# A change to a kernel

A Trainium2 kernel in raw Bass. Each change is traced through the code before it is run; then its result is given, and at the end why.

## The inputs

From the reference program:

~~~python
kernel_name = 'mk_adaln_ffn_d1_seqx_r4_e36ea9'
~~~

The reference program's inputs, by name, type and shape:

~~~text
x: float32 [2, 1024, 256]
cond_512: float32 [2, 128]
L0_cond_W_dec: float32 [128, 7710]
L0_cond_b_dec: float32 [7710]
L0_cond_V: float32 [30, 256]
L0_ffn_w1: float32 [1024, 256]
L0_ffn_w2: float32 [256, 1024]
~~~

## The kernel

This version passes the check below. Parts that the changes do not touch are left out, as marked.

~~~python
import concourse.bass as bass
from concourse import mybir
# ... lines 3 to 8 stand in the diff
AXX = mybir.AxisListType.X
# ... lines 10 to 15 stand in the diff
BANK_RANKS = 15
LOAD_RANKS = ((0, 8), (8, 15), (15, 23), (23, 30))
def adaln_ffn(nc, x, x_tr, small, w_dec, w1_tr, w2_tr, out):
    B, S, D = x.shape
    TPB = S // P
    NT = B * TPB
    DC = D // P
    K = RANKS
    H = w1_tr.shape[2]
    HC = H // P
    HALF = H // 2
    NP = NT // 2
    NQD = NT // 4
    assert B == 2 and D == 2 * P and H == 8 * P and NT == 16
    BLOCKS = 4
# ... lines 31 to 37 stand in the diff
    ctx = ExitStack()
    with ctx:
        def sb(name, shape, dt=FP32):
            return ctx.enter_context(nc.sbuf_tensor(name, shape, dt))
        def pb(name, shape, dt=FP32):
            return ctx.enter_context(nc.psum_tensor(name, shape, dt))
        def sem(name):
# ... lines 45 to 51 stand in the diff
        h_pair = [w_dec_all[:, k * 2 * H:(k + 1) * 2 * H].rearrange("p (i h) -> p i h", i=2) for k in range(NH)]
        small_sb = sb("small_sb", [P, small.shape[1]])
        u_copies = sb("u_copies", [P, DC, K, 32])
        u_sb = sb("u_sb", [P, DC, K, B])
        u_last = sb("u_last", [P, B])
        warm = sb("warm", [P, 1])
# ... lines 58 to 75 stand in the diff
        y_q = [sb(f"y_q{k}", [P, 2, D]) for k in range(2)]
        yq_h = [sb(f"yq_h{k}", [P, 2, D], BF16) for k in range(2)]
        yq_t = sb("yq_t", [P, NP, 2, DC, P], BF16)
        y_inv = sb("y_inv", [P, AHEAD, 2])
        y_rcp = sb("y_rcp", [P, AHEAD, 2])
# ... lines 81 to 96 stand in the diff
        b_dec_last = small_sb[:, 32 + P:33 + P]
        v_sb = small_sb[:, 33 + P:33 + P + D]
        b_dec_sb = small_sb[:, 33 + P + D:].rearrange("p (a k) -> p a k", a=DC)
        ps_h = [pb(f"ps_h{k}", [P, 2, 512]) for k in range(2)]
        ps_y = pb("ps_y", [P, 2, 512])
        ps_o = pb("ps_o", [P, 512])
# ... lines 103 to 122 stand in the diff
        s_small = sem("small_loaded")
        s_wdec = [sem(f"w_dec_loaded{n}") for n in range(LOADS)]
        s_w1 = [sem(f"w1_loaded{a}") for a in range(DC)]
        s_w2 = [sem(f"w2_loaded{n}") for n in range(2)]
        s_xt = [sem(f"x_tr_loaded{n}") for n in range(4)]
        s_x = [sem(f"x_loaded{n}") for n in range(B)]
        s_warm = sem("warm_zeroed")
        s_warmh = sem("warm_h_zeroed")
# ... lines 131 to 136 stand in the diff
        s_uturn = sem("u_turned")
        s_usb = sem("u_ready")
        s_ulast = sem("u_bias_row_product")
        s_ulastc = sem("u_bias_row_ready")
        s_w1sum = sem("w1_magnitudes_summed")
        s_w2sum = sem("w2_magnitudes_summed")
        s_wtot = sem("weight_magnitudes_totalled")
# ... lines 144 to 154 stand in the diff
        y_max_ready = sem("y_max_ready")
        y_inv_ready = sem("y_inv_ready")
        y_rcp_ready = sem("y_rcp_ready")
# ... lines 158 to 163 left out
        mm1_done = sem("mm1_done")
        gelu_done = sem("gelu_done")
        pair_max_ready = sem("pair_max_ready")
        pair_inv_ready = sem("pair_inv_ready")
        pair_rcp_ready = sem("pair_rcp_ready")
        pair_c_ready = sem("pair_c_ready")
        h_max_ready = sem("h_max_ready")
        h_inv_ready = sem("h_inv_ready")
# ... lines 172 to 187 stand in the diff
        store_done = [sem(f"store_done{k}") for k in range(NO)]
        def place(n):
            return n // TPB, n % TPB
        def yqt_count(p):
            return 16 * (p // 2)
        def c1_of(n):
            p, i = n // 2, n % 2
            return c1[:, p, i:i + 1] if p < AHEAD else pair_c[:, p - AHEAD, i:i + 1]
        def c2_of(n):
            return pair_c[:, n // 2, 2 + n % 2:3 + n % 2] if n < SINGLE else c2[:, n:n + 1]
        block = ctx.enter_context(nc.Block())
        @block.sync
        def _(sp):
            def load_wdec(n):
                sp.dma_start(w_dec_all[:, starts[n]:starts[n + 1]], w_dec[:, starts[n]:starts[n + 1]]).then_inc(s_wdec[n], 16)
            def load_xt(n0, n1, done):
                sp.dma_start(x_t[:, n0:n1, :, :], x_tr[:, n0:n1, :, :]).then_inc(done, 16)
            def load_x(b, t0, t1, done):
                sp.dma_start(x_sb[:, b, t0:t1, :], x_v[:, b, t0:t1, :]).then_inc(done, 16)
            def transpose_yq(p):
                sp.wait_ge(yqh_ready, p - 1)
# ... lines 209 to 216 stand in the diff
            def store(n0, n1):
                b, t = place(n0)
                p, i = n0 // 2, n0 % 2
                sp.wait_ge(out_ready, n1)
                sp.dma_start(out_v[:, b, t:t + n1 - n0, :], o_sb[p % NO][:, i:i + n1 - n0, :]).then_inc(store_done[p % NO], 16)
            for a in range(DC):
                sp.dma_start(w1_sb[:, a, :], w1_tr[:, a, :]).then_inc(s_w1[a], 16)
# ... lines 224 to 228 left out
            for n in range(2):
                part = slice(n * HC // 2, (n + 1) * HC // 2)
                sp.dma_start(w2_sb[:, part, :], w2_tr[:, part, :]).then_inc(s_w2[n], 16)
            load_xt(4, 8, s_xt[2])
            load_xt(8, NT, s_xt[3])
            for b in range(B):
# ... lines 235 to 250 stand in the diff
            for k in range(NO):
                sp.wait_ge(store_done[k], 16 * (NP // NO + (1 if k == (NP - 1) % NO else 0)))
        @block.gpsimd
        def _(pool):
            pool.memset(warm_h[:, :], 0.0).then_inc(s_warmh, 1)
            pool.memset(ones[:, :], 1.0).then_inc(s_ones, 1)
            pool.memset(warm[:, :], 0.0).then_inc(s_warm, 1)
            pool.memset(ident[:, :], 0.0).then_inc(s_ident0, 1)
            pool.wait_ge(s_ident0, 1)
            pool.affine_select(out=ident[:, :], in_=ident[:, :], compare_op=ALU.not_equal, fill=1.0, base=0,
# ... lines 261 to 276 stand in the diff
                    pool.wait_ge(yqt_landed[p % 2], yqt_count(p - 2))
# ... lines 278 to 288 stand in the diff
            def quantise_h(n):
                if n < SINGLE:
# ... lines 291 to 329 stand in the diff
            def product_u(n):
                a, h = n // 4, n % 4 // 2
                k0, k1 = (32 * (k - h * BANK_RANKS) for k in LOAD_RANKS[n % 4])
                pe.wait_ge(s_wdec[n], 16)
                for q in range(BLOCKS):
                    last = nc.tensor.matmul(ps_u[a][32 * q:32 * q + 32, h, k0:k1], mu, w_dec_sb[n][:, q, :],
                                            start=True, stop=True)
# ... lines 337 to 346 stand in the diff
                        n = 4 * q + i
                        if q == 0 and a == 0 and i % 2 == 0:
                            pe.wait_ge(s_xt[i // 2], 16)
                        last = nc.tensor.matmul(ps_z[32 * i:32 * i + K, 0:P], u_sb[:, a, :, place(n)[0]], x_t[:, n, a, :],
                                                start=(a == 0), stop=(a == DC - 1))
                if DC - 1 in halves:
                    last.then_inc(z_done, 1)
            def product_y(p):
                pe.wait_ge(z_copied, p // 2 + 1)
                if p >= 2:
                    pe.wait_ge(yq_ready, 2 * p if p > 2 else 2)
                for i in range(2):
                    r = 32 * (2 * (p % 2) + i)
                    last = nc.tensor.matmul(y_of[p][:, i, 0:D], z_t[p // 2][r:r + K, :], v_sb[r:r + K, :], start=True, stop=True)
                last.then_inc(y_done, 1)
            def transpose_yq(n):
# ... lines 363 to 369 stand in the diff
                if n < 3:
                    pe.wait_ge(yqt_copied, n + 1)
                elif n >= 4 and n % 2 == 0:
                    pe.wait_ge(yqt_landed[p % 2], yqt_count(p))
                if n == 1:
                    pe.wait_ge(yq_ready, 4)
                if n >= 2:
                    pe.wait_ge(gelu_done, n - 1)
                for half in range(2):
                    for c in range(DC):
# ... lines 380 to 417 stand in the diff
            product_ulast()
            keep_warm(7)
            product_u(0)
            keep_warm(2)
            product_u(1)
# ... lines 423 to 429 stand in the diff
            keep_warm(3)
            pe.wait_ge(s_s1, 1)
# ... lines 432 to 438 left out
            product_y(0)
            product_y(1)
# ... lines 441 to 446 left out
            for a in range(DC):
                pe.wait_ge(s_w1q[a], 1)
            product_1(0)
# ... lines 450 to 492 stand in the diff
                elif p >= 2:
                    act.wait_ge(yqt_done, p)
                for i in range(2):
                    if p < AHEAD:
                        act.wait_ge(y_rcp_ready, 2 * p + 1 + (i if p == 0 else 1))
                    else:
                        act.wait_ge(pair_rcp_ready, p - AHEAD + 1)
                    scale = y_rcp[:, p, i:i + 1] if p < AHEAD else pair_rcp[:, p - AHEAD, i:i + 1]
                    nc.scalar.activation(y_q[p % 2][:, i, :], y_of[p][:, i, 0:D], ACT.Copy,
                                         bias=MAGIC, scale=scale).then_inc(yq_ready, 1)
            def gelu(n):
                act.wait_ge(mm1_done, n + 1)
                if n < 2 * AHEAD:
                    act.wait_ge(c1_ready, n // 2 + 1)
                else:
                    act.wait_ge(pair_c_ready, n // 2 - AHEAD + 1)
                if n >= 2 * NH:
# ... lines 510 to 521 stand in the diff
            act.wait_ge(s_w1[0], 16)
            magnitudes(w1_sb[:, 0, :], w1_sum[:, 0:1], s_w1sum)
            act.wait_ge(s_s1, 2)
            for a in range(DC):
                round_w(w1_r[:, a, :], w1_sb[:, a, :], s_rcp[:, 0:1], s_w1r[a])
# ... lines 527 to 590 stand in the diff
            def turn_u(a, h):
                ranks = slice(h * BANK_RANKS, (h + 1) * BANK_RANKS)
# ... lines 593 to 595 left out
                nc.vector.tensor_tensor(u_sb[:, a, ranks, :], u_copies[:, a, ranks, 0:B],
                                        b_dec_sb[:, a, ranks].unsqueeze(2).broadcast_to([P, BANK_RANKS, B]), ALU.add).then_inc(s_usb, 1)
            def add_u_last(q):
                dve.wait_ge(z_done, q + 1)
                if q == 0:
                    dve.wait_ge(s_ulastc, 1)
                b = place(4 * q)[0]
                nc.vector.tensor_scalar(z_t[q][:, :], ps_z[:, 0:P], u_last[:, b:b + 1], None, ALU.add).then_inc(z_copied, 1)
            def y_maximum(p, i0=0, i1=2):
                dve.wait_ge(y_done, p + 1)
                nc.vector.tensor_reduce(y_max[p][:, i0:i1], y_of[p][:, i0:i1, 0:D], AXX, ALU.max,
                                        apply_absolute_value=True).then_inc(y_max_ready, i1 - i0)
            def y_scales(p, i0=0, i1=2):
                dve.wait_ge(y_max_ready, 2 * p + i1)
                nc.vector.tensor_scalar(y_inv[:, p, i0:i1], y_max[p][:, i0:i1], EPS, 1.0 / QMAX,
                                        ALU.max, ALU.mult).then_inc(y_inv_ready, i1 - i0)
                dve.wait_ge(y_inv_ready, 2 * p + i1)
                nc.vector.reciprocal(y_rcp[:, p, i0:i1], y_inv[:, p, i0:i1]).then_inc(y_rcp_ready, i1 - i0)
            def copy_yqt(n):
# ... lines 615 to 633 stand in the diff
                                        apply_absolute_value=True).then_inc(h_max_ready, 1)
            def h_scales(n):
                dve.wait_ge(h_max_ready, n - SINGLE + 1)
                nc.vector.tensor_scalar(h_inv[:, n:n + 1], h_max[:, n:n + 1], EPS, 1.0 / QMAX,
                                        ALU.max, ALU.mult).then_inc(h_inv_ready, 1)
                dve.wait_ge(h_inv_ready, n - SINGLE + 1)
                nc.vector.reciprocal(h_rcp[:, n:n + 1], h_inv[:, n:n + 1]).then_inc(h_rcp_ready, 1)
            def output(n):
                b, t = place(n)
                dve.wait_ge(mm2_done, n + 1)
                if n < SINGLE:
                    dve.wait_ge(pair_c_ready, n // 2 + 1)
                else:
                    dve.wait_ge(c2_ready, n - SINGLE + 1)
                if n == 0:
                    dve.wait_ge(s_x[0], 16)
                if n == TPB:
                    dve.wait_ge(s_x[1], 16)
                p, i = n // 2, n % 2
                if p >= NO and i == 0:
                    dve.wait_ge(store_done[p % NO], 16 * (p // NO))
                nc.vector.scalar_tensor_tensor(o_sb[p % NO][:, i, :], o_of[n], c2_of(n), x_sb[:, b, t, :],
                                               ALU.mult, ALU.add).then_inc(out_ready, 1)
# ... lines 657 to 670 stand in the diff
            add_u_last(0)
# ... lines 672 to 733 stand in the diff
    import numpy as _np
    B, S, D = x.shape
    K, H = L0_cond_V.shape[0], L0_ffn_w1.shape[0]
    DC, HC, TPB = D // P, H // P, S // P
    assert K == RANKS
    def quadrants(rows):
        a = _np.zeros((4, 32) + rows.shape[1:], rows.dtype)
        a[:, :K] = rows
        return a.reshape((P,) + rows.shape[1:])
    x_tr = x.reshape(B, P, TPB, DC, P).transpose(4, 0, 2, 3, 1).reshape(P, B * TPB, DC, P)
    small = _np.concatenate([_np.tile(cond_512.T, (1, 32 // B)), quadrants(L0_cond_W_dec[:, D * K:].T).T,
                             quadrants(L0_cond_b_dec[D * K:, None]), quadrants(L0_cond_V),
                             L0_cond_b_dec[:D * K].reshape(DC, P, K).transpose(1, 0, 2).reshape(P, -1)], axis=1)
    w = L0_cond_W_dec[:, :D * K].reshape(P, DC, 4, 32, K).transpose(0, 1, 2, 4, 3)
    w_dec = _np.concatenate([w[:, a, :, k0:k1, :].reshape(P, -1) for a in range(DC) for k0, k1 in LOAD_RANKS], axis=1)
    w1_tr = L0_ffn_w1.T.reshape(DC, P, H).transpose(1, 0, 2)
    w2_tr = L0_ffn_w2.T.reshape(HC, P, D).transpose(1, 0, 2)
    return {"x": x, "x_tr": x_tr, "small": small, "w_dec": w_dec, "w1_tr": w1_tr, "w2_tr": w2_tr}
def kernel(**inputs):
# ... lines 753 to 758 left out
    for name, a in _laid_out(**{name: _np.asarray(a) for name, a in inputs.items()}).items():
        a = _np.ascontiguousarray(a)
        arrays[f"in_{name}_dram"] = a
        args.append(nc.dram_tensor(f"in_{name}_dram", a.shape, _mybir.dt.from_np(a.dtype), kind="ExternalInput").ap())
# ... lines 763 to 766 left out
~~~

## The check

Each version is built for the chip and then run in the instruction-level simulator with its race detector on. The run must end, and the outputs must be finite and agree with the reference within bounds. A version can fail by a data race, a semaphore race, a deadlock, NaN or inf, wrong values, a read of memory that it has not written, or a refusal by the build. The simulator fills memory that was never written with NaN and refuses most reads of bytes that still belong to an earlier tile.

## Change 1, to the kernel above

~~~diff
--- before.py
+++ after.py
@@ -3,6 +3,7 @@
 from contextlib import ExitStack
 FP32 = mybir.dt.float32
 BF16 = mybir.dt.bfloat16
+FP16 = mybir.dt.float16
 I16 = mybir.dt.int16
 ALU = mybir.AluOpType
 ACT = mybir.ActivationFunctionType
@@ -10,6 +11,7 @@
 P = 128
 OFFSET = 16384.0
 MAGIC = 1.5 * 2 ** 23 + OFFSET
+H_OFFSET = 1024.0 + 128.0
 EPS = 1e-5
 QMAX = 127.0
 RANKS = 30
@@ -31,7 +33,8 @@
     BN = BANK_RANKS * 32
     LOADS = DC * len(LOAD_RANKS)
     LAG = 6
-    PAIRS, AHEAD = 5, 3
+    PAIRS, AHEAD = 7, 3
+    Y_PAIRS = NP - AHEAD
     SINGLE = 2 * PAIRS
     x_v = x.rearrange("b (p t) c -> p b t c", t=TPB)
     out_v = out.rearrange("b (p t) c -> p b t c", t=TPB)
@@ -45,7 +48,7 @@
             return ctx.enter_context(nc.semaphore(name))
         x_sb = sb("x_sb", [P, B, TPB, D])
         x_t = sb("x_t", [P, NT, DC, P])
-        NH, NQ, NB, NO = 3, 3, 3, 2
+        NH, NB, NO = 3, 4, 4
         w_dec_all = sb("w_dec_all", [P, D * K])
         starts = [sum(BLOCKS * 32 * (k1 - k0) for k0, k1 in (LOAD_RANKS * DC)[:n]) for n in range(LOADS + 1)]
         w_dec_sb = [w_dec_all[:, starts[n]:starts[n + 1]].rearrange("p (q n) -> p q n", q=BLOCKS) for n in range(LOADS)]
@@ -58,18 +61,20 @@
         warm_h = sb("warm_h", [P, 512], BF16)
         ident = sb("ident", [P, P])
         ident_h = sb("ident_h", [P, P], BF16)
+        ident_f = sb("ident_f", [P, P], FP16)
+        offsets = sb("offsets", [P, P], FP16)
         ones = sb("ones", [P, P])
         w1_sb = sb("w1_sb", [P, DC, H])
         w2_sb = sb("w2_sb", [P, HC, D])
-        w1_r = sb("w1_r", [P, DC, H])
-        w2_r = sb("w2_r", [P, HC, D])
-        w1_n = sb("w1_n", [P, DC, H], BF16)
-        w2_n = sb("w2_n", [P, HC, D], BF16)
+        w1_r = sb("w1_r", [P, DC, H], I16)
+        w2_r = sb("w2_r", [P, HC, D], I16)
         w1_t = sb("w1_t", [P, DC, H], BF16)
-        w2_t = sb("w2_t", [P, HC, D], BF16)
+        w2_t = sb("w2_t", [P, HC, D], FP16)
+        w2_off = sb("w2_off", [P, D], FP16)
         w_abs = sb("w_abs", [P, H])
         w1_sum = sb("w1_sum", [P, 2])
-        w2_sum = sb("w2_sum", [P, 2])
+        w2_sum = sb("w2_sum", [P, 3])
+        w_all = sb("w_all", [P, 2])
         s12 = sb("s12", [P, 4])
         s_rcp = sb("s_rcp", [P, 2])
         z_t = [sb(f"z_t{k}", [P, P]) for k in range(NQD)]
@@ -81,16 +86,14 @@
         c1 = sb("c1", [P, AHEAD, 2])
         pair_inv = sb("pair_inv", [P, PAIRS, 4])
         pair_rcp = sb("pair_rcp", [P, PAIRS, 4])
-        first_max = sb("first_max", [P, 4])
+        pair_max = sb("pair_max", [P, PAIRS, 4])
         pair_c = sb("pair_c", [P, PAIRS, 4])
-        h_q = [sb(f"h_q{k}", [P, H]) for k in range(NQ)]
-        hq_h = [sb(f"hq_h{k}", [P, H], BF16) for k in range(NB)]
-        hq_t = [sb(f"hq_t{k}", [P, HC, P], BF16) for k in range(LAG)]
+        hq_h = [sb(f"hq_h{k}", [P, H], FP16) for k in range(NB)]
+        hq_t = [sb(f"hq_t{k}", [P, HC, P], FP16) for k in range(LAG)]
         h_max = sb("h_max", [P, NT])
         h_inv = sb("h_inv", [P, NT])
         h_rcp = sb("h_rcp", [P, NT])
         c2 = sb("c2", [P, NT])
-        last_max = sb("last_max", [P, 2])
         o_sb = [sb(f"o_sb{k}", [P, 2, D]) for k in range(NO)]
         mu = small_sb[:, 0:32]
         w_dec_last = small_sb[:, 32:32 + P]
@@ -103,20 +106,19 @@
         ps_z = pb("ps_z", [P, 512])
         def low_half(t):
             return t.bitcast(BF16).rearrange("p (n two) -> p n two", two=2)[:, :, 0]
-        def bf16_blocks(bank, n):
-            return bank[:, 0:n * P // 2].bitcast(BF16).rearrange("p (c q) -> p c q", c=n)
+        def blocks(bank, n, dt=BF16):
+            return bank[:, 0:n * P // 2].bitcast(dt).rearrange("p (c q) -> p c q", c=n)
         yq_low = [low_half(y_q[k][:, :, :].rearrange("p t c -> p (t c)")) for k in range(2)]
-        hq_low = [low_half(h_q[k][:, :]) for k in range(NQ)]
         ps_u = [ps_y, ps_h[1]]
         ps_ulast = ps_h[0][:, 0, 0:B]
         ps_idle = ps_h[0][:, 1, :]
-        ps_sum = ps_z[:, D:D + 1]
-        ps_yqt = [bf16_blocks(ps_o, DC), bf16_blocks(ps_z, DC), bf16_blocks(ps_o, 2 * DC)]
+        ps_sum = [ps_z[:, D:D + 2], ps_y[:, 1, D + 8:D + 11]]
+        ps_off = ps_o[:, 0:D]
+        ps_yqt = [blocks(ps_o, DC), blocks(ps_z, DC), blocks(ps_o, 2 * DC)]
         y_of = [ps_h[1] if p == 1 else ps_y for p in range(NP)]
         y_max = [y_of[p][:, :, D] for p in range(AHEAD)]
-        pair_max = [first_max[:, :]] + [ps_y[:, 0, D:D + 4]] * (PAIRS - 1)
-        ps_hqt = {NT - 2: [bf16_blocks(ps_y[:, half, :], HC // 2) for half in range(2)],
-                  NT - 1: [bf16_blocks(ps_h[0][:, half, :], HC // 2) for half in range(2)]}
+        ps_hqt = {NT - 2: [blocks(ps_y[:, half, :], HC // 2, FP16) for half in range(2)],
+                  NT - 1: [blocks(ps_h[0][:, half, :], HC // 2, FP16) for half in range(2)]}
         o_of = [(ps_o, ps_z)[n % 2][:, 0:D] for n in range(NT)]
         def h_tile(n):
             return h_pair[n // 2 % NH][:, n % 2, :]
@@ -131,6 +133,8 @@
         s_ident0 = sem("ident_zeroed")
         s_ident = sem("ident_ready")
         s_identh = sem("ident_bf16_ready")
+        s_identf = sem("ident_fp16_ready")
+        s_offs = sem("offsets_ready")
         s_ones = sem("ones_ready")
         s_psz = sem("ps_z_zeroed")
         s_u = sem("u_product")
@@ -144,11 +148,12 @@
         s_s1 = sem("w1_scale_ready")
         s_s2 = sem("w2_scale_ready")
         s_w1r = [sem(f"w1_rounded{a}") for a in range(DC)]
-        s_w1n = [sem(f"w1_narrowed{a}") for a in range(DC)]
         s_w1q = [sem(f"w1_ready{a}") for a in range(DC)]
         s_w2r = [sem(f"w2_rounded{n}") for n in range(2)]
-        s_w2n = [sem(f"w2_narrowed{n}") for n in range(2)]
         s_w2q = [sem(f"w2_ready{n}") for n in range(2)]
+        s_wall = sem("weight_total_ready")
+        s_offsum = sem("w2_row_sums")
+        s_w2off = sem("w2_offsets_ready")
         z_done = sem("z_done")
         z_copied = sem("z_copied")
         y_done = sem("y_pair_done")
@@ -172,16 +177,11 @@
         h_rcp_ready = sem("h_rcp_ready")
         c2_ready = sem("c2_ready")
         hq_ready = sem("hq_ready")
-        hqh_first = sem("hq_bf16_first_half_ready")
-        hqh_second = sem("hq_bf16_second_half_ready")
         hqt_landed = [sem(f"hqt_landed{k}") for k in range(LAG)]
         mm2_done = sem("mm2_done")
         out_ready = sem("out_ready")
         hqt14_done = sem("tile14_hqt_half_done")
         hqt14_copied = [sem(f"tile14_hqt_copied{n}") for n in range(2)]
-        last_mm1 = sem("last_mm1_first_half_done")
-        last_gelu = [sem(f"last_gelu_done{n}") for n in range(2)]
-        last_max_ready = sem("last_h_half_maximum")
         last_hq = [sem(f"last_hq_ready{n}") for n in range(2)]
         last_hqt = sem("last_hqt_half_done")
         last_hqt_copied = [sem(f"last_hqt_copied{n}") for n in range(2)]
@@ -209,8 +209,7 @@
                 sp.dma_start_transpose(yq_t[:, p, :, :, :].rearrange("p t c q -> p (t c) q"),
                                        yq_h[p % 2][:, :, :].rearrange("p t c -> p (t c)")).then_inc(yqt_landed[p % 2], 16)
             def transpose_hq(n):
-                sp.wait_ge(hqh_first, n + 1)
-                sp.wait_ge(hqh_second, n + 1)
+                sp.wait_ge(hq_ready, n + 1)
                 if n >= LAG:
                     sp.wait_ge(mm2_done, n - LAG + 1)
                 sp.dma_start_transpose(hq_t[n % LAG][:, :, :], hq_h[n % NB][:, :]).then_inc(hqt_landed[n % LAG], 16)
@@ -235,16 +234,13 @@
                 load_x(b, 0, TPB, s_x[b])
             transpose_yq(AHEAD - 1)
             for p in range(PAIRS):
+                if p < Y_PAIRS:
+                    transpose_yq(p + AHEAD)
+                transpose_hq(2 * p)
+                transpose_hq(2 * p + 1)
                 if p >= LAG // 2:
                     store(2 * p - LAG, 2 * p - LAG + 2)
-                transpose_yq(p + AHEAD)
-                transpose_hq(2 * p)
-                transpose_hq(2 * p + 1)
-            for n in range(SINGLE, NT - 2):
-                if n % 2 == 0:
-                    store(n - LAG, n - LAG + 2)
-                transpose_hq(n)
-            for n in range(NT - 2 - LAG, NT - 2, 2):
+            for n in range(SINGLE - LAG, NT - 2, 2):
                 store(n, n + 2)
             store(NT - 2, NT - 1)
             store(NT - 1, NT)
@@ -261,16 +257,19 @@
                                pattern=[[-1, P]], channel_multiplier=1).then_inc(s_ident, 1)
             pool.wait_ge(s_ident, 1)
             pool.tensor_copy(ident_h[:, :], ident[:, :]).then_inc(s_identh, 1)
+            pool.tensor_copy(ident_f[:, :], ident[:, :]).then_inc(s_identf, 1)
+            pool.memset(offsets[:, :], H_OFFSET).then_inc(s_offs, 1)
             def scale_y(p):
                 pool.wait_ge(y_inv_ready, 2 * p + 2)
                 if p == 0:
                     pool.wait_ge(s_s1, 1)
                 pool.tensor_tensor(c1[:, p, :], y_inv[:, p, :], s12[:, 0:2], ALU.mult).then_inc(c1_ready, 1)
             def scale_pair(p):
+                cols = slice(0 if p < Y_PAIRS else 2, 4)
                 pool.wait_ge(pair_inv_ready, p + 1)
                 if p == 0:
                     pool.wait_ge(s_s2, 1)
-                pool.tensor_tensor(pair_c[:, p, :], pair_inv[:, p, :], s12[:, :], ALU.mult).then_inc(pair_c_ready, 1)
+                pool.tensor_tensor(pair_c[:, p, cols], pair_inv[:, p, cols], s12[:, cols], ALU.mult).then_inc(pair_c_ready, 1)
             def narrow_y(p):
                 pool.wait_ge(yq_ready, 2 * p + 2)
                 if p >= 4:
@@ -278,11 +277,14 @@
                 pool.tensor_scalar(yq_h[p % 2][:, :, :].rearrange("p t c -> p (t c)"),
                                    y_q[p % 2][:, :, :].rearrange("p t c -> p (t c)"), 1.0, -MAGIC,
                                    ALU.mult, ALU.add).then_inc(yqh_ready, 1)
+            def part_of(w, n):
+                return w[:, n * HC // 2:(n + 1) * HC // 2, :].rearrange("p t c -> p (t c)")
             def round_w2(n):
-                part = slice(n * HC // 2, (n + 1) * HC // 2)
                 pool.wait_ge(s_s2, 2)
-                pool.tensor_scalar(w2_r[:, part, :].rearrange("p t c -> p (t c)"), w2_sb[:, part, :].rearrange("p t c -> p (t c)"),
-                                   s_rcp[:, 1:2], MAGIC, ALU.mult, ALU.add).then_inc(s_w2r[n], 1)
+                pool.tensor_scalar(part_of(w2_r, n), part_of(w2_sb, n), s_rcp[:, 1:2], None, ALU.mult).then_inc(s_w2r[n], 1)
+            def clip_w2(n):
+                pool.wait_ge(s_w2r[n], 1)
+                pool.tensor_scalar(part_of(w2_t, n), part_of(w2_r, n), 1.0, -1.0, ALU.min, ALU.max).then_inc(s_w2q[n], 1)
             def scale_h(n):
                 pool.wait_ge(h_inv_ready, n - SINGLE + 1)
                 pool.tensor_tensor(c2[:, n:n + 1], h_inv[:, n:n + 1], s12[:, 2:3], ALU.mult).then_inc(c2_ready, 1)
@@ -291,39 +293,29 @@
                     pool.wait_ge(pair_rcp_ready, n // 2 + 1)
                 else:
                     pool.wait_ge(h_rcp_ready, n - SINGLE + 1)
-                if n >= NQ:
-                    pool.wait_ge(hqh_first, n - NQ + 1)
-                    pool.wait_ge(hqh_second, n - NQ + 1)
-                scale = pair_rcp[:, n // 2, 2 + n % 2:3 + n % 2] if n < SINGLE else h_rcp[:, n:n + 1]
-                pool.tensor_scalar(h_q[n % NQ][:, :], h_tile(n), scale, MAGIC, ALU.mult, ALU.add).then_inc(hq_ready, 1)
-            def narrow_h(n):
-                pool.wait_ge(hq_ready, n + 1)
                 if n >= NB:
                     pool.wait_ge(hqt_landed[(n - NB) % LAG], 16 * ((n - NB) // LAG + 1))
-                pool.tensor_scalar(hq_h[n % NB][:, HALF:], h_q[n % NQ][:, HALF:], 1.0, -MAGIC,
-                                   ALU.mult, ALU.add).then_inc(hqh_second, 1)
-            for p in range(AHEAD):
+                scale = pair_rcp[:, n // 2, 2 + n % 2:3 + n % 2] if n < SINGLE else h_rcp[:, n:n + 1]
+                pool.tensor_scalar(hq_h[n % NB][:, :], h_tile(n), scale, H_OFFSET, ALU.mult, ALU.add).then_inc(hq_ready, 1)
+            for p in range(AHEAD - 1):
                 scale_y(p)
             for n in range(2):
                 round_w2(n)
+            scale_y(AHEAD - 1)
             narrow_y(AHEAD - 1)
+            for n in range(2):
+                clip_w2(n)
             for p in range(PAIRS):
+                quantise_h(2 * p)
                 scale_pair(p)
-                quantise_h(2 * p)
-                narrow_h(2 * p)
-                narrow_y(p + AHEAD)
+                if p < Y_PAIRS:
+                    narrow_y(p + AHEAD)
                 quantise_h(2 * p + 1)
-                narrow_h(2 * p + 1)
-            for n in range(SINGLE, NT - 1):
-                quantise_h(n)
-                if n < NT - 2:
-                    narrow_h(n)
+            quantise_h(NT - 2)
+            for n in range(SINGLE, NT):
                 scale_h(n)
-            scale_h(NT - 1)
         @block.tensor
         def _(pe):
-            def transpose_half(dst, src):
-                return nc.tensor.transpose(dst, src, ident_h[:, :])
             def keep_warm(n):
                 for _ in range(n):
                     nc.tensor.matmul(ps_idle, warm_h[:, 0:P], warm_h[:, :], start=True, stop=True)
@@ -337,10 +329,15 @@
                 last.then_inc(s_u, 1)
             def product_ulast():
                 nc.tensor.matmul(ps_ulast, w_dec_last, mu[:, 0:B], start=True, stop=True).then_inc(s_ulast, 1)
-            def total(part):
+            def total(k, part):
+                nc.tensor.matmul(ps_sum[k], ones[:, :], part, start=True, stop=True).then_inc(s_wtot, 1)
+            def offset_sums():
                 for n in range(2):
-                    last = nc.tensor.matmul(ps_sum, ones[:, :], part[:, n:n + 1], start=(n == 0), stop=(n == 1))
-                last.then_inc(s_wtot, 1)
+                    pe.wait_ge(s_w2q[n], 1)
+                pe.wait_ge(s_identf, 1)
+                for t in range(HC):
+                    last = nc.tensor.matmul(ps_off, ident_f[:, :], w2_t[:, t, :], start=(t == 0), stop=(t == HC - 1))
+                last.then_inc(s_offsum, 1)
             def product_z(q, halves=range(DC)):
                 for a in halves:
                     for i in range(4):
@@ -363,7 +360,7 @@
                 pe.wait_ge(yq_ready, (1, 2, 4)[n])
                 i0, i1 = ((0, 1), (1, 2), (0, 2))[n]
                 for c in range(DC * i0, DC * i1):
-                    last = transpose_half(ps_yqt[n][:, c - DC * i0, :], yq_low[n // 2][:, c * P:(c + 1) * P])
+                    last = nc.tensor.transpose(ps_yqt[n][:, c - DC * i0, :], yq_low[n // 2][:, c * P:(c + 1) * P], ident_h[:, :])
                 last.then_inc(yqt_done, 1)
             def product_1(n):
                 k, p = n % 2, n // 2
@@ -380,38 +377,29 @@
                         last = nc.tensor.matmul(ps_h[k][:, half, :], yq_t[:, p, n % 2, c, :],
                                                 w1_t[:, c, half * HALF:(half + 1) * HALF],
                                                 start=(c == 0), stop=(c == DC - 1))
-                    if n == NT - 1 and half == 0:
-                        last.then_inc(last_mm1, 1)
                 last.then_inc(mm1_done, 1)
             def product_2(n):
                 k = n % LAG
-                if n < NT - 2:
-                    pe.wait_ge(hqt_landed[k], 16 * (n // LAG + 1))
-                for half in range(2):
-                    if n == 0:
-                        pe.wait_ge(s_w2q[half], 1)
-                    if n >= NT - 2:
-                        pe.wait_ge((hqt14_copied, last_hqt_copied)[n - NT + 2][half], 1)
+                if n == 0:
+                    pe.wait_ge(s_offs, 1)
+                    pe.wait_ge(s_w2off, 1)
                 if n == 1:
                     pe.wait_ge(z_copied, NQD)
                 if n >= 2:
                     pe.wait_ge(out_ready, n - 1)
+                nc.tensor.matmul(o_of[n], offsets[:, :], w2_off[:, :], start=True, stop=False)
+                if n < NT - 2:
+                    pe.wait_ge(hqt_landed[k], 16 * (n // LAG + 1))
                 for t in range(HC):
-                    last = nc.tensor.matmul(o_of[n], hq_t[k][:, t, :], w2_t[:, t, :], start=(t == 0), stop=(t == HC - 1))
+                    if n >= NT - 2 and t % (HC // 2) == 0:
+                        pe.wait_ge((hqt14_copied, last_hqt_copied)[n - NT + 2][t // (HC // 2)], 1)
+                    last = nc.tensor.matmul(o_of[n], hq_t[k][:, t, :], w2_t[:, t, :], start=False, stop=(t == HC - 1))
                 last.then_inc(mm2_done, 1)
-            def transpose_14(half):
-                if half == 0:
-                    pe.wait_ge(hq_ready, NT - 1)
+            def transpose_hq(n, half):
                 for t in range(HC // 2):
                     c = half * HC // 2 + t
-                    last = transpose_half(ps_hqt[NT - 2][half][:, t, :], hq_low[(NT - 2) % NQ][:, c * P:(c + 1) * P])
-                last.then_inc(hqt14_done, 1)
-            def transpose_last(half):
-                pe.wait_ge(last_hq[half], 1)
-                for t in range(HC // 2):
-                    c = half * HC // 2 + t
-                    last = transpose_half(ps_hqt[NT - 1][half][:, t, :], hq_low[(NT - 1) % NQ][:, c * P:(c + 1) * P])
-                last.then_inc(last_hqt, 1)
+                    last = nc.tensor.transpose(ps_hqt[n][half][:, t, :], hq_h[n % NB][:, c * P:(c + 1) * P], ident_f[:, :])
+                last.then_inc((hqt14_done, last_hqt)[n - NT + 2], 1)
             pe.wait_ge(s_warmh, 1)
             keep_warm(9)
             pe.wait_ge(s_small, 16)
@@ -423,7 +411,7 @@
             pe.wait_ge(s_ones, 1)
             pe.wait_ge(s_psz, 1)
             pe.wait_ge(s_w1sum, 2)
-            total(w1_sum)
+            total(0, w1_sum[:, :])
             for n in range(2, LOADS - 1):
                 keep_warm(2)
                 product_u(n)
@@ -450,43 +438,45 @@
             pe.wait_ge(yqt_copied, 2)
             pe.wait_ge(s_xt[2], 16)
             product_z(1)
+            pe.wait_ge(s_w2sum, 3)
+            total(1, w2_sum[:, :])
             transpose_yq(2)
             product_1(1)
-            pe.wait_ge(s_w2sum, 2)
-            pe.wait_ge(z_copied, 2)
-            total(w2_sum)
+            pe.wait_ge(s_s2, 1)
             product_y(2)
             product_1(2)
+            product_1(3)
             pe.wait_ge(s_xt[3], 16)
-            pe.wait_ge(s_s2, 1)
             product_z(2)
             product_y(3)
-            product_1(3)
+            product_1(4)
+            product_1(5)
+            product_y(4)
+            offset_sums()
             pe.wait_ge(z_copied, 3)
             product_z(3)
-            product_y(4)
-            for j in range(4, NT):
+            for j in range(6, NT):
                 product_1(j)
-                for n in {14: (8, 9), 15: (10, 11)}.get(j, (j - LAG,)):
-                    if n >= 0:
-                        product_2(n)
-                if j % 2 == 1 and j // 2 < PAIRS:
-                    product_y(j // 2 + AHEAD)
+                if j % 2 == 0 and j // 2 + 2 < NP:
+                    product_y(j // 2 + 2)
+                product_2(j - LAG)
+            product_2(NT - 6)
+            product_2(NT - 5)
+            pe.wait_ge(hq_ready, NT - 1)
+            for half in range(2):
+                transpose_hq(NT - 2, half)
             product_2(NT - 4)
             for half in range(2):
-                transpose_14(half)
-            for half in range(2):
-                transpose_last(half)
+                pe.wait_ge(last_hq[half], 1)
+                transpose_hq(NT - 1, half)
             for n in range(NT - 3, NT):
                 product_2(n)
         @block.scalar
         def _(act):
-            def copy_q(dst, src):
-                return nc.scalar.activation(dst, src.bitcast(I16), ACT.Copy, bias=-OFFSET)
-            def magnitudes(w_half, part, done):
-                nc.scalar.activation(w_abs[:, :], w_half, ACT.Abs, accum_out=part).then_inc(done, 1)
+            def magnitudes(w_part, part, done):
+                nc.scalar.activation(w_abs[:, 0:w_part.shape[1]], w_part, ACT.Abs, accum_out=part).then_inc(done, 1)
             def round_w(dst, src, scale, done):
-                nc.scalar.activation(dst, src, ACT.Copy, bias=MAGIC, scale=scale).then_inc(done, 1)
+                nc.scalar.activation(dst, src, ACT.Copy, scale=scale).then_inc(done, 1)
             def quantise_y(p):
                 if p >= 4:
                     act.wait_ge(yqh_ready, p - 3)
@@ -510,12 +500,6 @@
                     act.wait_ge(hq_ready, n - 2 * NH + 1)
                 nc.scalar.activation(h_tile(n), ps_h[n % 2][:, :, :].rearrange("p a n -> p (a n)"), ACT.Gelu,
                                      scale=c1_of(n)).then_inc(gelu_done, 1)
-            def narrow_h(n):
-                act.wait_ge(hq_ready, n + 1)
-                if n >= NB:
-                    act.wait_ge(hqt_landed[(n - NB) % LAG], 16 * ((n - NB) // LAG + 1))
-                nc.scalar.activation(hq_h[n % NB][:, 0:HALF], h_q[n % NQ][:, 0:HALF], ACT.Copy,
-                                     bias=-MAGIC).then_inc(hqh_first, 1)
             act.dma_start(small_sb[:, :], small).then_inc(s_small, 16)
             act.wait_ge(s_warm, 1)
             nc.scalar.activation(warm[:, :], warm[:, :], ACT.Gelu)
@@ -527,64 +511,47 @@
             act.wait_ge(s_w1sum, 2)
             act.wait_ge(s_w2[0], 16)
             magnitudes(w2_sb[:, 0:HC // 2, :].rearrange("p t c -> p (t c)"), w2_sum[:, 0:1], s_w2sum)
+            act.wait_ge(s_w2sum, 1)
+            act.wait_ge(s_w2[1], 16)
+            magnitudes(w2_sb[:, HC // 2:3 * HC // 4, :].rearrange("p t c -> p (t c)"), w2_sum[:, 1:2], s_w2sum)
             quantise_y(0)
             quantise_y(1)
-            def narrow_w2(n):
-                part = slice(n * HC // 2, (n + 1) * HC // 2)
-                act.wait_ge(s_w2r[n], 1)
-                nc.scalar.activation(w2_n[:, part, :].rearrange("p t c -> p (t c)"), w2_r[:, part, :].rearrange("p t c -> p (t c)"),
-                                     ACT.Copy, bias=-MAGIC).then_inc(s_w2n[n], 1)
             gelu(0)
             gelu(1)
             quantise_y(2)
-            gelu(2)
-            narrow_w2(0)
-            quantise_y(3)
-            gelu(3)
-            narrow_w2(1)
-            narrow_h(0)
-            narrow_h(1)
-            for p in range(2, PAIRS + 1):
-                gelu(2 * p)
-                if p + 2 < NP:
-                    quantise_y(p + 2)
-                gelu(2 * p + 1)
-                narrow_h(2 * p - 2)
-                narrow_h(2 * p - 1)
-            for n in range(SINGLE + 2, NT - 1):
+            for p in range(AHEAD, NP):
+                gelu(2 * p - 4)
+                gelu(2 * p - 3)
+                if p == AHEAD + 1:
+                    act.wait_ge(s_offsum, 1)
+                    nc.scalar.activation(w2_off[:, :], ps_off, ACT.Copy, scale=-1.0).then_inc(s_w2off, 1)
+                quantise_y(p)
+            for n in range(2 * NP - 4, NT):
                 gelu(n)
-                narrow_h(n - 2)
-            narrow_h(NT - 3)
-            for half in range(2):
-                act.wait_ge((last_mm1, mm1_done)[half], (1, NT)[half])
-                act.wait_ge(hq_ready, NT - 2 * NH)
-                nc.scalar.activation(h_tile(NT - 1)[:, half * HALF:(half + 1) * HALF], ps_h[1][:, half, :], ACT.Gelu,
-                                     scale=c1_of(NT - 1)).then_inc(last_gelu[half], 1)
             act.wait_ge(hqt14_done, 1)
             act.wait_ge(mm2_done, NT - 2 - LAG + 1)
-            copy_q(hq_t[(NT - 2) % LAG][:, 0:HC // 2, :], ps_hqt[NT - 2][0]).then_inc(hqt14_copied[0], 1)
+            nc.scalar.activation(hq_t[(NT - 2) % LAG][:, 0:HC // 2, :], ps_hqt[NT - 2][0], ACT.Copy).then_inc(hqt14_copied[0], 1)
             act.wait_ge(h_rcp_ready, NT - SINGLE)
-            act.wait_ge(hqh_second, NT - NQ)
-            nc.scalar.activation(h_q[(NT - 1) % NQ][:, HALF:], h_tile(NT - 1)[:, HALF:], ACT.Copy, bias=MAGIC,
+            act.wait_ge(hqt_landed[(NT - 1 - NB) % LAG], 16 * ((NT - 1 - NB) // LAG + 1))
+            nc.scalar.activation(hq_h[(NT - 1) % NB][:, HALF:], h_tile(NT - 1)[:, HALF:], ACT.Copy, bias=H_OFFSET,
                                  scale=h_rcp[:, NT - 1:NT]).then_inc(last_hq[1], 1)
             act.wait_ge(last_hqt, 2)
             act.wait_ge(mm2_done, NT - 1 - LAG + 1)
-            copy_q(hq_t[(NT - 1) % LAG][:, HC // 2:, :], ps_hqt[NT - 1][1]).then_inc(last_hqt_copied[1], 1)
+            nc.scalar.activation(hq_t[(NT - 1) % LAG][:, HC // 2:, :], ps_hqt[NT - 1][1], ACT.Copy).then_inc(last_hqt_copied[1], 1)
         @block.vector
         def _(dve):
             def copy_q(dst, src):
                 return nc.vector.tensor_scalar(dst, src.bitcast(I16), -OFFSET, None, ALU.add)
-            def magnitudes(w_half, part, done):
-                nc.vector.tensor_reduce(part, w_half, AXX, ALU.add, apply_absolute_value=True).then_inc(done, 1)
-            def scales(k, n, ready):
-                dve.wait_ge(s_wtot, n)
-                nc.vector.tensor_scalar(s12[:, 2 * k:2 * k + 2], ps_sum.broadcast_to([P, 2]), 1.0 / (H * D), EPS,
+            def magnitudes(w_part, part, done):
+                nc.vector.tensor_reduce(part, w_part, AXX, ALU.add, apply_absolute_value=True).then_inc(done, 1)
+            def scales(k, ready):
+                dve.wait_ge(s_wtot, k + 1)
+                nc.vector.tensor_reduce(w_all[:, k:k + 1], ps_sum[k], AXX, ALU.add).then_inc(s_wall, 1)
+                dve.wait_ge(s_wall, k + 1)
+                nc.vector.tensor_scalar(s12[:, 2 * k:2 * k + 2], w_all[:, k:k + 1].broadcast_to([P, 2]), 1.0 / (H * D), EPS,
                                         ALU.mult, ALU.max).then_inc(ready, 1)
                 dve.wait_ge(ready, 1)
                 nc.vector.reciprocal(s_rcp[:, k:k + 1], s12[:, 2 * k:2 * k + 1]).then_inc(ready, 1)
-            def narrow_w(dst, src, ready, done):
-                dve.wait_ge(ready, 1)
-                nc.vector.tensor_scalar(dst, src, -MAGIC, None, ALU.add).then_inc(done, 1)
             def clip_w(dst, src, ready, done):
                 dve.wait_ge(ready, 1)
                 nc.vector.tensor_scalar(dst, src, 1.0, -1.0, ALU.min, ALU.max).then_inc(done, 1)
@@ -615,19 +582,21 @@
                 dve.wait_ge(yqt_done, n + 1)
                 p, i0, i1 = ((0, 0, 1), (0, 1, 2), (1, 0, 2))[n]
                 copy_q(yq_t[:, p, i0:i1, :, :].rearrange("p t c q -> p (t c) q"), ps_yqt[n]).then_inc(yqt_copied, 1)
+            def pair_h_maximum(p):
+                dve.wait_ge(gelu_done, 2 * p + 2)
+                nc.vector.tensor_reduce(pair_max[:, p, 2:4], h_pair[p % NH], AXX, ALU.max,
+                                        apply_absolute_value=True).then_inc(pair_max_ready, 1)
             def pair_y_maximum(p):
                 dve.wait_ge(y_done, p + AHEAD + 1)
-                nc.vector.tensor_reduce(pair_max[p][:, 0:2], ps_y[:, :, 0:D], AXX, ALU.max,
-                                        apply_absolute_value=True).then_inc(pair_max_ready, 1)
-            def pair_h_maximum(p):
-                dve.wait_ge(gelu_done, 2 * p + 2)
-                nc.vector.tensor_reduce(pair_max[p][:, 2:4], h_pair[p % NH], AXX, ALU.max,
+                nc.vector.tensor_reduce(pair_max[:, p, 0:2], ps_y[:, :, 0:D], AXX, ALU.max,
                                         apply_absolute_value=True).then_inc(pair_max_ready, 1)
             def pair_scales(p):
-                dve.wait_ge(pair_max_ready, 2 * p + 2)
-                nc.vector.tensor_scalar(pair_inv[:, p, :], pair_max[p], EPS, 1.0 / QMAX, ALU.max, ALU.mult).then_inc(pair_inv_ready, 1)
+                cols = slice(0 if p < Y_PAIRS else 2, 4)
+                dve.wait_ge(pair_max_ready, 2 * p + 2 if p < Y_PAIRS else p + 1 + Y_PAIRS)
+                nc.vector.tensor_scalar(pair_inv[:, p, cols], pair_max[:, p, cols], EPS, 1.0 / QMAX,
+                                        ALU.max, ALU.mult).then_inc(pair_inv_ready, 1)
                 dve.wait_ge(pair_inv_ready, p + 1)
-                nc.vector.reciprocal(pair_rcp[:, p, :], pair_inv[:, p, :]).then_inc(pair_rcp_ready, 1)
+                nc.vector.reciprocal(pair_rcp[:, p, cols], pair_inv[:, p, cols]).then_inc(pair_rcp_ready, 1)
             def h_maximum(n):
                 dve.wait_ge(gelu_done, n + 1)
                 nc.vector.tensor_reduce(h_max[:, n:n + 1], h_tile(n), AXX, ALU.max,
@@ -657,14 +626,13 @@
             nc.vector.memset(ps_z[:, :], 0.0).then_inc(s_psz, 1)
             dve.wait_ge(s_w1[1], 16)
             magnitudes(w1_sb[:, 1, :], w1_sum[:, 1:2], s_w1sum)
-            scales(0, 1, s_s1)
+            scales(0, s_s1)
             dve.wait_ge(s_small, 16)
             dve.wait_ge(s_ulast, 1)
             nc.vector.tensor_scalar(u_last[:, :], ps_ulast, b_dec_last, None, ALU.add).then_inc(s_ulastc, 1)
             turn_u(0, 0)
             for a in range(DC):
-                narrow_w(w1_n[:, a, :], w1_r[:, a, :], s_w1r[a], s_w1n[a])
-                clip_w(w1_t[:, a, :], w1_n[:, a, :], s_w1n[a], s_w1q[a])
+                clip_w(w1_t[:, a, :], w1_r[:, a, :], s_w1r[a], s_w1q[a])
             turn_u(0, 1)
             turn_u(1, 0)
             turn_u(1, 1)
@@ -672,62 +640,46 @@
             for i in range(2):
                 y_maximum(0, i, i + 1)
                 y_scales(0, i, i + 1)
+            copy_yqt(0)
             y_maximum(1)
-            copy_yqt(0)
             y_scales(1)
             copy_yqt(1)
             dve.wait_ge(s_w2[1], 16)
-            magnitudes(w2_sb[:, HC // 2:, :].rearrange("p t c -> p (t c)"), w2_sum[:, 1:2], s_w2sum)
+            magnitudes(w2_sb[:, 3 * HC // 4:, :].rearrange("p t c -> p (t c)"), w2_sum[:, 2:3], s_w2sum)
             add_u_last(1)
+            scales(1, s_s2)
             copy_yqt(2)
-            scales(1, 2, s_s2)
             y_maximum(2)
             y_scales(2)
-            def clip_w2(n):
-                part = slice(n * HC // 2, (n + 1) * HC // 2)
-                clip_w(w2_t[:, part, :], w2_n[:, part, :], s_w2n[n], s_w2q[n])
             for p in range(PAIRS):
-                if p >= LAG // 2:
-                    output(2 * p - LAG)
-                    output(2 * p - LAG + 1)
-                if p == 0:
-                    pair_h_maximum(p)
-                pair_y_maximum(p)
-                if p > 0:
-                    pair_h_maximum(p)
+                pair_h_maximum(p)
+                if p > 2:
+                    output(2 * p - 5)
+                if p < Y_PAIRS:
+                    pair_y_maximum(p)
                 pair_scales(p)
-                if p == 0:
-                    add_u_last(2)
-                    add_u_last(3)
-                    clip_w2(0)
-                if p == 1:
-                    clip_w2(1)
-            for n in range(SINGLE, NT - 1):
-                output(n - LAG)
-                if n == NT - 2:
-                    output(n - LAG + 1)
+                if p < 2:
+                    add_u_last(p + 2)
+                else:
+                    output(2 * p - 4)
+            for n in range(SINGLE, NT):
                 h_maximum(n)
                 h_scales(n)
-            output(SINGLE)
-            for half in range(2):
-                dve.wait_ge(last_gelu[half], 1)
-                nc.vector.tensor_reduce(last_max[:, half:half + 1], h_tile(NT - 1)[:, half * HALF:(half + 1) * HALF], AXX,
-                                        ALU.max, apply_absolute_value=True).then_inc(last_max_ready, 1)
-            dve.wait_ge(last_max_ready, 2)
-            nc.vector.tensor_tensor(h_max[:, NT - 1:NT], last_max[:, 0:1], last_max[:, 1:2], ALU.max).then_inc(h_max_ready, 1)
-            h_scales(NT - 1)
+                if n == SINGLE:
+                    output(NT - 7)
             dve.wait_ge(h_rcp_ready, NT - SINGLE)
-            dve.wait_ge(hqh_first, NT - NQ)
-            nc.vector.tensor_scalar(h_q[(NT - 1) % NQ][:, 0:HALF], h_tile(NT - 1)[:, 0:HALF], h_rcp[:, NT - 1:NT], MAGIC,
+            dve.wait_ge(hqt_landed[(NT - 1 - NB) % LAG], 16 * ((NT - 1 - NB) // LAG + 1))
+            nc.vector.tensor_scalar(hq_h[(NT - 1) % NB][:, 0:HALF], h_tile(NT - 1)[:, 0:HALF], h_rcp[:, NT - 1:NT], H_OFFSET,
                                     ALU.mult, ALU.add).then_inc(last_hq[0], 1)
+            output(NT - 6)
             dve.wait_ge(hqt14_done, 2)
             dve.wait_ge(mm2_done, NT - 2 - LAG + 1)
-            copy_q(hq_t[(NT - 2) % LAG][:, HC // 2:, :], ps_hqt[NT - 2][1]).then_inc(hqt14_copied[1], 1)
-            output(SINGLE + 1)
+            nc.vector.tensor_copy(hq_t[(NT - 2) % LAG][:, HC // 2:, :], ps_hqt[NT - 2][1]).then_inc(hqt14_copied[1], 1)
+            output(NT - 5)
             dve.wait_ge(last_hqt, 1)
             dve.wait_ge(mm2_done, NT - 1 - LAG + 1)
-            copy_q(hq_t[(NT - 1) % LAG][:, 0:HC // 2, :], ps_hqt[NT - 1][0]).then_inc(last_hqt_copied[0], 1)
-            for n in range(SINGLE + 2, NT):
+            nc.vector.tensor_copy(hq_t[(NT - 1) % LAG][:, 0:HC // 2, :], ps_hqt[NT - 1][0]).then_inc(last_hqt_copied[0], 1)
+            for n in range(NT - 4, NT):
                 output(n)
 _OUT = (2, 1024, 256)
 def _laid_out(x, cond_512, L0_cond_W_dec, L0_cond_b_dec, L0_cond_V, L0_ffn_w1, L0_ffn_w2):
~~~

### Trace

1. Hunks in order.
- Constants: FP16, H_OFFSET = 1152, PAIRS 5 to 7, Y_PAIRS = 5, SINGLE = 14; NB = 4, NO = 4, NQ gone.
- SBUF: `ident_f`, `offsets`, `w2_off`, `w_all`, `pair_max` added; `w1_r`, `w2_r` become I16; `w1_n`, `w2_n`, `h_q`, `first_max`, `last_max` gone; `hq_h`, `hq_t`, `w2_t` become FP16.
- PSUM: `ps_sum[0]` is in ps_z, `ps_sum[1]` in ps_y bank 1, `ps_off` in ps_o; `ps_hqt` is fp16.
- Semaphores: s_identf, s_offs, s_wall, s_offsum, s_w2off added; the narrowing ones removed.
- SP: transposes of a pair before its store. Pool: w2 clip, direct fp16 quantise. PE: offset matmul, new order. ACT and DVE: new order, no narrowing. Inputs and layout unchanged.

2. Space. w_r loses 8 KiB, w_n 8 KiB, h_q 12 KiB; `o_sb` gains 4 KiB, hq_h 2 KiB. The total falls.

3. Is the fp16 offset exact? `h * scale + 1152` lies in 1025 to 1279, where fp16 spacing is 1, so the narrowing write rounds to an integer. Row sums of 8 ternary values are exact in fp16. `offsets.T @ w2_off` gives -1152 times the full column sum. Partial sums stay below 1024 * 1279, about 1.3 million, under 2^24. Exact.

4. Weights: `activation(dst, src, ACT.Copy, scale=scale)` into I16, and the Pool form, rely on the float to int16 cast rounding to nearest. The Trainium skill does not say how it rounds. A truncating cast would give wrong values; this stays as a risk. The clip reads int16 with 1.0 and -1.0, like the existing I16 read in `copy_q`.

5. `total(1)` writes ps_y bank 1. Can ACT still be reading y pair 0 there? PE waits `s_w2sum` 3. The third increment is DVE's, after `copy_yqt(1)`, which waits yqt_done 2, whose transposes wait yq_ready 2. Both pair-0 reads are over, and DVE's y_scales(0) too. `product_y(2)` then waits `s_s2` 1, after the reduction of `ps_sum[1]`. The bank is clean. ACT's wait for s_w2sum 1 cannot be met by DVE's increment, which depends on ACT's later quantise_y(0).

6. Widths: w2_sb parts are 4, 2 and 2 blocks: 1024, 512, 512 columns, fitting `w_abs[:, 0:w_part.shape[1]]`; w2_sum columns 0, 1, 2 are all written. `ps_sum[0]` is D:D+2, read by `scales(0)` before PE passes its `s_s1` wait, ahead of the z work.

7. offset_sums. ps_o last held yqt 2; product_1(2) waited yqt_copied 3. w2_t is waited by s_w2q 0 and 1, ident_f by s_identf. ACT reads ps_off after s_offsum, and product_2(0) waits s_w2off before its start matmul in the same bank. One group, eight matmuls, start only at t = 0: accumulation is as the Trainium skill's PSUM page requires.

8. First trips for deadlock. PE: product_1(1), product_y(2), product_1(2), (3), z(2), y(3), product_1(4). The last needs yqt_landed[0] 16, from narrow_y(2), which follows round_w2 (s_s2 2) and scale_y(2). product_1(5) needs gelu_done 4. product_y(4) needs yq_ready 8: quantise_y(3) needs pair_rcp_ready 1, which needs gelu_done 2 and y_done 4, both behind; z_copied 3 comes from add_u_last(2) after pair_scales(0). ACT waits s_offsum after gelu(5); PE's offset_sums follows product_1(5) and needs only Pool's clips. No cycle.

9. Middle trip, j = 8. product_1(8) needs yqt_landed[0] 32: narrow_y(4) after quantise_h(2), pair_rcp_ready 2. product_y(6) needs yq_ready 12: quantise_y(5), pair_rcp_ready 3, y_done 6, given at j = 6. product_2(2) needs out_ready 1: output(0) in DVE trip 2. At j = 9 out_ready 2 needs output(1) in trip 3, behind gelu_done 8; product_1(7) is done. At j = 11 out_ready 4 needs output(3) behind gelu_done 10; product_1(9) is done. At j = 15 out_ready 8 needs output(7) behind gelu_done 14; product_1(13) is done.

10. Pairs 5 and 6 skip y columns. Max count wait is p + 6: 11 and 12; increments are 10 + 1, then 10 + 2. `cols` 2:4 is the part written and the only part read by `c2_of`. gelu(15) reads pair_c[4] columns 0:2, written since 4 < 5.

11. hq_h slots. quantise_h(4) waits hqt_landed[0] 16 and quantise_h(14) waits hqt_landed[4] 32, from tile 10. Tile 15 uses slot 3: both halves wait hqt_landed[5] 32, from tile 11. h_tile reuse: gelu(n) waits hq_ready n-5, and quantise came after the maximum through pair_rcp_ready. hq_t reuse waits mm2_done n-5. Two transfers never share a semaphore in flight, as tile n+6 waits for product_2(n).

12. Tail. product_2(11) needs output(9), after h_scales(14), gelu_done 15. Then hq_ready 15: quantise_h(14) is Pool's fifteenth. Tile 14 transposes go to ps_y banks 0 and 1; pair 7 was read before yq_ready 16, implied by product_1(14)'s landing wait. ACT copies bank 0, DVE bank 1. product_2(12) needs out_ready 11: output(10), placed before DVE's hqt14 wait. PE then waits last_hq[1], after ACT's tile-14 copy, whose transposes are done. product_2(13) needs output(11), which needs mm2_done 12. product_2(14) needs output(12), after DVE's last copy, whose transposes precede product_2(13). Closed. ps_h[0] was freed by gelu(14), implied by h_rcp_ready 2.

13. Stores. Outputs run 0 to 15: trip 2 gives 0, trips 3 to 6 give 1-2, 3-4, 5-6, 7-8, then 9, 10, 11, 12 to 15. output(8) waits store_done[0] 16, from store(0, 2) after hq(7); output(14) waits store_done[3] 16, from store(6, 8) at SP trip 6. Final waits: 32, 32, 32, 48; slot 3 gets pair 3 and two single stores. Counts agree.

14. product_2(1) writes ps_z after `z_copied` 4; later tiles wait out_ready n-1, so the bank's previous tile was read before the start matmul. The wait inside the group for tiles 14 and 15 disturbs nothing, since no other PE group starts between.

15. Operands: both matmul sides are fp16; transposes write fp16 as their input; DMA transpose takes a 2-byte dtype. Pool touches SBUF only. No removed name is used in the printed lines. The unprinted PE lines 441-446 must hold the first transposes; not guessed at.

16. The riskiest access is `total(1)` into ps_y, closed by `pe.wait_ge(s_w2sum, 3)` and `pe.wait_ge(s_s1...)`'s later counterpart `pe.wait_ge(s_s2, 1)`. The remaining doubt is the int16 rounding. Forecast: a pass.

Verdict before the run: it passes the check (chance of passing: 85 in 100).

### Result

The version passed the check. It also gave the right result on a Trainium2 chip.

## Why change 1 passed

A near version deadlocked:

~~~text
DeadlockException: Deadlock detected!
simulate(): machine quiescent with 43 timeline(s) still parked — deadlock:
  core 0 I-201: parked on SemWait { wait: SyncWait { sync_type: semaphore, id: 166, ant_name: Some("pair_rcp_ready"), wait_mode: sem_ge_imm, wait_value: Some(4), wait_reg: None }, receive_overhead_ns: 8 }
  core 0 I-499: parked on SemWait { wait: SyncWait { sync_type: semaphore, id: 180, ant_name: Some("out_ready"), wait_mode: sem_ge_imm, wait_value: Some(1), wait_reg: None }, receive_overhead_ns: 29 }
~~~

From that version to this one:

~~~diff
--- before.py
+++ after.py
@@ -458,7 +458,7 @@
             for j in range(6, NT):
                 product_1(j)
+                if j % 2 == 0 and j // 2 + 2 < NP:
+                    product_y(j // 2 + 2)
                 product_2(j - LAG)
-                if j % 2 == 1 and j // 2 + 2 < NP:
-                    product_y(j // 2 + 2)
             product_2(NT - 6)
             product_2(NT - 5)
@@ -654,4 +654,6 @@
             for p in range(PAIRS):
                 pair_h_maximum(p)
+                if p > 2:
+                    output(2 * p - 5)
                 if p < Y_PAIRS:
                     pair_y_maximum(p)
@@ -659,25 +661,24 @@
                 if p < 2:
                     add_u_last(p + 2)
-                if p >= LAG // 2:
-                    output(2 * p - LAG)
-                    output(2 * p - LAG + 1)
+                else:
+                    output(2 * p - 4)
             for n in range(SINGLE, NT):
                 h_maximum(n)
                 h_scales(n)
                 if n == SINGLE:
-                    output(SINGLE - LAG)
+                    output(NT - 7)
             dve.wait_ge(h_rcp_ready, NT - SINGLE)
             dve.wait_ge(hqt_landed[(NT - 1 - NB) % LAG], 16 * ((NT - 1 - NB) // LAG + 1))
             nc.vector.tensor_scalar(hq_h[(NT - 1) % NB][:, 0:HALF], h_tile(NT - 1)[:, 0:HALF], h_rcp[:, NT - 1:NT], H_OFFSET,
                                     ALU.mult, ALU.add).then_inc(last_hq[0], 1)
-            output(SINGLE - LAG + 1)
+            output(NT - 6)
             dve.wait_ge(hqt14_done, 2)
             dve.wait_ge(mm2_done, NT - 2 - LAG + 1)
             nc.vector.tensor_copy(hq_t[(NT - 2) % LAG][:, HC // 2:, :], ps_hqt[NT - 2][1]).then_inc(hqt14_copied[1], 1)
-            output(SINGLE - LAG + 2)
+            output(NT - 5)
             dve.wait_ge(last_hqt, 1)
             dve.wait_ge(mm2_done, NT - 1 - LAG + 1)
             nc.vector.tensor_copy(hq_t[(NT - 1) % LAG][:, 0:HC // 2, :], ps_hqt[NT - 1][0]).then_inc(last_hqt_copied[0], 1)
-            for n in range(SINGLE - LAG + 3, NT):
+            for n in range(NT - 4, NT):
                 output(n)
 _OUT = (2, 1024, 256)
~~~

The easiest break was a circular wait between PE and DVE. In DVE's trip 3, `pair_y_maximum(3)` waits `y_done` 7, which only `product_y(6)` raises.

In the near version PE issued `product_y(6)` at j = 9. Before it, at j = 8, stood `product_2(2)` with `pe.wait_ge(out_ready, n - 1)`, value 1. DVE's first output, `output(2 * p - LAG)`, came only at the end of trip 3, behind that same `pair_y_maximum(3)`. PE therefore waited on DVE and DVE on PE.

The message fits. Among the printed waits, `out_ready` 1 occurs only in `product_2(2)`. `pair_rcp_ready` 4 is Pool's `quantise_h(6)`, waiting for `pair_scales(3)`. ACT's `quantise_y(6)` has the same wait, but it stands behind `gelu(9)`, which needs `product_1(9)` at j = 9.

This version cuts the cycle twice. `product_y(j // 2 + 2)` runs at even j before `product_2(j - LAG)`, so `y_done` 7 comes at j = 8 ahead of the wait. `output(2 * p - 4)` gives `output(0)` in trip 2, whose `pair_y_maximum(2)` needs `y_done` 6, not 7, and that is raised at j = 6. Later, `output(2 * p - 5)` stands before `pair_y_maximum(p)`. Whether one cut alone would do was not run.

The rule comes from the code: each queue runs its waits in order, and no wait may need an increment placed behind it through another engine.

The trace in hindsight. The forecast was right. Step 9 decided it: it placed `product_y(6)` and `output(0)` ahead of the waits that need them, and steps 12 and 13 closed the tail and the stores.

Step 8: "needs only Pool's clips" is false. `offset_sums` also waits `s_identf`, as step 7 says; Pool raises it earlier, so nothing changes.

Step 16: "The riskiest access is `total(1)` into ps_y" passes over the PE and DVE wait cycle that the near version met. Its `pe.wait_ge(s_s1...)` shortens `pe.wait_ge(s_s1, 1)`, which guards `ps_sum[0]` in ps_z.

The simulator and chip runs settle step 4's doubt about int16 rounding for these inputs. Step 15's remark on the left-out PE lines is an inference that the printed code does not show directly.

To carry over. When a software pipeline's lag or pair count changes, take the first trip where PE waits for `out_ready` and check that the DVE trip holding that output needs no `product_y` issued later on PE.
